# A change to a kernel

A Trainium2 kernel in raw Bass. Each change is traced through the code before it is run; then its result is given, and at the end why.

## The kernel

This version passes the check below. Parts that the changes do not touch are left out, as marked.

~~~python
from contextlib import ExitStack
import numpy as np
import concourse.bass as bass
from concourse import mybir
F32 = mybir.dt.float32
# ... lines 6 to 11 stand in the diff
AX = mybir.AxisListType
P = 128
TOKENS, DIM = 4096, 256
HEADS, HEAD_DIM = 16, 16
STRIP = 512
STRIPS = TOKENS // STRIP
BLOCKS = STRIP // P
DC = DIM // P
GROUP = 4
GROUPS = HEADS // GROUP
GCOL = 32
TERMS = ((0, 0), (0, 1), (1, 0), (1, 1), (0, 2), (2, 0))
TROWS = len(TERMS) * HEAD_DIM
MROWS = 3
SCALE = HEAD_DIM ** -0.5
STRIDE = 8
NSTR = TOKENS // STRIDE
# ... lines 29 to 36 left out
EXPERTS = 4
# ... lines 38 to 41 left out
        self.engine, self.sem, self.n = engine, sem, 0
    def then(self, instruction):
        instruction.then_inc(self.sem, 1)
        self.n += 1
    def settle(self):
        self.engine.wait_ge(self.sem, self.n)
# ... lines 48 to 52 left out
def products(pe, out_ap, left, right, chunks):
    pairs = [(l, r, c) for c in range(chunks) for l, r in ((0, 0), (0, 1), (1, 0))]
    for n, (l, r, c) in enumerate(pairs):
        m = pe.matmul(out_ap, left(l, c), right(r, c), start=(n == 0), stop=(n == len(pairs) - 1))
    return m
def _build(nc, ctx, d, out):
    pe, dve, act, pool, sp = nc.tensor, nc.vector, nc.scalar, nc.gpsimd, nc.sync
    def sem(name):
        return ctx.enter_context(nc.semaphore(name))
    def sbuf(stack, name, shape, dt=F32):
        return stack.enter_context(nc.sbuf_tensor(name, shape, dt))
# ... lines 64 to 71 left out
    psum = ctx.enter_context(nc.psum_tensor("psum", [P, 8, 512], F32))
    ident = sbuf(ctx, "ident", [P, P])
    ident_bf = sbuf(ctx, "ident_bf", [P, P], BF16)
    ident_h = sbuf(ctx, "ident_h", [P, P], F16)
    tri_key = sbuf(ctx, "tri_key", [P, P], BF16)
    tri_query = sbuf(ctx, "tri_query", [P, P], BF16)
    consts_in = sem("consts_in")
    chain, pool_chain = Chain(dve, sem("dve_chain")), Chain(pool, sem("pool_chain"))
    w = {}
    def matrix(stack, name, src, n_in, n_out, first=0):
        shape = [P, n_in // P, n_out - first]
        high, low = sbuf(stack, name + "_high", shape, F32R), sbuf(stack, name + "_low", shape, F32R)
        w[name] = (high, low)
        view = src[:, first:n_out].rearrange("(c p) n -> p c n", p=P)
        return [(view[:, c, :], high[:, c, :], low[:, c, :]) for c in range(n_in // P)]
# ... lines 87 to 90 left out
    def newton(ve, rs, t):
        chain.then(dve.tensor_tensor(t, rs, rs, ALU.mult))
        chain.settle()
        chain.then(dve.tensor_tensor(t, t, ve, ALU.mult))
        chain.settle()
        chain.then(dve.tensor_scalar(t, t, -0.5, 1.5, ALU.mult, ALU.add))
        chain.settle()
        return dve.tensor_tensor(rs, rs, t, ALU.mult)
    with ExitStack() as st1:
        weights_in, base_stored = sem("embed_weights_in"), [sem(f"base_stored{i}") for i in range(3)]
        stage_in = [sem(f"wqkv_in{i}") for i in range(DC)]
        x_in = [sem(f"x_in{i}") for i in range(3)]
        v_stored = [sem(f"v0_stored{i}") for i in range(2)]
        parts_stored = sem("parts0_stored")
        ones_set, based = sem("v0_ones_set"), sem("based")
# ... lines 106 to 113 stand in the diff
        gemm8_done, y_copied, summed = sem("gemm8_done"), sem("y_copied"), sem("base_summed")
        stage = [sbuf(st1, f"stage1_{i}", [P, 3 * DIM]) for i in range(DC)]
        bqkv = sbuf(st1, "bqkv0", [P, 3 * DIM])
        bqk_t = sbuf(st1, "bqk_t", [P, QK // P])
        bproj = sbuf(st1, "bproj0", [P, DIM])
# ... lines 119 to 143 left out
        def embed_sp():
            for tile, name in ((ident, "c_ident"), (ident_bf, "c_ident_bf"), (ident_h, "c_ident_h"),
                               (tri_key, "c_tri_key"), (tri_query, "c_tri_query")):
                sp.dma_start(tile[:], d[name]).then_inc(consts_in, 16)
            sp.dma_start(xs[0][:], rows_of(d["L0_attn_hidden_states"], 0)).then_inc(x_in[0], 16)
            for tile, src in ((bqkv[:], d["L0_attn_c_attn_b"].partition_broadcast(P)),
# ... lines 150 to 155 left out
                sp.dma_start(tile, src).then_inc(weights_in, 16)
# ... lines 157 to 159 left out
            for s in range(STRIPS):
# ... lines 161 to 170 left out
                for i, part in enumerate((p1, p2, p3)):
# ... lines 172 to 175 left out
        def embed_pe():
# ... lines 177 to 187 left out
            for s in range(STRIPS):
# ... lines 189 to 218 left out
                pe.wait_ge(quantised, s + 2)
# ... lines 220 to 226 left out
        def embed_act():
# ... lines 228 to 230 left out
            def high(s):
                act.wait_ge(turned, s + 1)
                if s >= 2:
                    act.wait_ge(v_done, 2 * (s - 1))
                    act.wait_ge(rounded, s)
                act.activation(xt[s % 2][0][:], pair(3 * s), ACT.Copy).then_inc(xt_high_set, 1)
            def square(n, width):
                act.wait_ge(rounded, n + 1)
                if n >= 1:
                    act.wait_ge(quantised, n)
                act.activation(q8_c[:, :, 0:width], q8_a[:, :, 0:width], ACT.Square).then_inc(squared, 1)
            def square_nans(n, width):
                act.wait_ge(marked, n + 1)
                act.activation(q8_c[:, :, 0:width], q8_c[:, :, 0:width], ACT.Square).then_inc(nan_squared, 1)
            root(0)
            high(0)
# ... lines 247 to 249 left out
            for s in range(STRIPS):
# ... lines 251 to 274 left out
                if s + 1 < STRIPS:
                    high(s + 1)
                for half in range(2):
# ... lines 278 to 280 left out
                    act.activation(ys[half][:].rearrange("p b n -> p (b n)"), psum[:, 6 + half, :], ACT.Copy,
                                   scale=product8[:, 0:1]).then_inc(y_copied, 1)
        def embed_dve():
            ve, sd, rs, t = (small[:, i, :] for i in range(4))
            def norm(s):
# ... lines 286 to 293 left out
                dve.tensor_scalar(ve, mv[:, :, 1], LN_EPS, None, ALU.add).then_inc(var_ready, 1)
# ... lines 295 to 306 left out
            def low(s):
                dve.wait_ge(xt_high_set, s + 1)
                dve.tensor_tensor(xt[s % 2][1][:], pair(3 * s), xt[s % 2][0][:].bitcast(F32), ALU.subtract).then_inc(xt_split, 1)
            def round_fp8(n, src, scale_column, width):
                a, b = q8_a[:, :, 0:width], q8_b[:, :, 0:width]
                chain.then(dve.tensor_scalar(a, src, recip[:, scale_column:scale_column + 1], None, ALU.mult))
# ... lines 313 to 315 left out
                chain.then(dve.tensor_scalar(b, b, 2.0 ** -6, 1.5 * 2.0 ** 20, ALU.max, ALU.mult))
                chain.settle()
                chain.then(dve.tensor_tensor(a, a, b, ALU.add))
                chain.settle()
                dve.tensor_tensor(a, a, b, ALU.subtract).then_inc(rounded, 1)
            def find_nans(n, width):
                c = q8_c[:, :, 0:width]
                dve.wait_ge(squared, n + 1)
                dve.tensor_scalar(c, c, FP8_FIRST_NAN ** 2, 3e38, ALU.is_ge, ALU.mult).then_inc(marked, 1)
            def write(n, width, out_tile):
                dve.wait_ge(rounded, n + 1)
                dve.wait_ge(nan_squared, n + 1)
                dve.scalar_tensor_tensor(out=out_tile, in0=q8_c[:, :, 0:width], scalar=0.0, in1=q8_a[:, :, 0:width],
                                         op0=ALU.mult, op1=ALU.add).then_inc(quantised, 1)
            def quantise(s):
                high, lo = xt[s % 2]
                dve.wait_ge(xt_split, s + 1)
                chain.then(dve.tensor_tensor(q8_x[:], high[:].bitcast(F32), lo[:].bitcast(F32), ALU.add))
                chain.settle()
                dve.wait_ge(quantised, s + 1)
                round_fp8(s + 1, q8_x[:], 0, STRIP)
            norm(0)
            low(0)
# ... lines 339 to 344 left out
            chain.then(dve.tensor_tensor(product8[:], scales[:, 0:1], scales[:, 1:2], ALU.mult))
# ... lines 346 to 352 left out
            for s in range(STRIPS):
                vt = ves[s % 2]
                for half in range(2):
# ... lines 356 to 358 left out
                    for i in range(2):
                        b = 2 * half + i
                        dve.tensor_tensor(
                            vt[:, b, :].rearrange("p (h n) -> p h n", n=GCOL)[:, :, 0:HEAD_DIM],
                            psum[:, 6 + half, i * DIM:(i + 1) * DIM].rearrange("p (h n) -> p h n", n=HEAD_DIM),
                            bqkv[:, QK:QK + DIM].rearrange("p (h n) -> p h n", n=HEAD_DIM), ALU.add).then_inc(v_biased, 1)
# ... lines 365 to 371 left out
                for half in range(2):
                    for i in range(2):
# ... lines 374 to 377 left out
                        m = dve.scalar_tensor_tensor(out=rest[:, f, :], in0=pair(3 * s + 1 + half)[:, i, :], scalar=bqk_t[:, f:f + 1],
                                                     in1=p1[:, f, :], op0=ALU.add, op1=ALU.subtract)
                    m.then_inc(rested, 1)
                if s + 1 < STRIPS:
                    low(s + 1)
                for half in range(2):
                    y = ys[half]
                    dve.wait_ge(y_copied, 2 * s + half + 1)
                    chain.then(dve.tensor_tensor(y[:], y[:], bias8[:].unsqueeze(1).broadcast_to([P, 2, DIM]), ALU.add))
# ... lines 387 to 389 left out
                    dve.tensor_tensor(x_half, x_half, y[:], ALU.add).then_inc(summed, 1)
                if s + 1 < STRIPS:
                    quantise(s + 1)
        def embed_pool():
            for tile in ves:
                pool.memset(tile[:], 1.0).then_inc(ones_set, 1)
            def base(s):
                pool.wait_ge(normed, s + 1)
                x = xs[s % 3]
                for b in range(BLOCKS):
                    m = pool.tensor_tensor(x[:, b, :], x[:, b, :], bproj[:], ALU.add)
# ... lines 401 to 422 left out
    def attend(jobs, stage, splits, past):
        sparse = jobs == (0,)
        groups = [(a, g) for a in jobs for g in range(GROUPS)]
        units = [(a, g, j if n % 2 == 0 else STRIPS - 1 - j) for n, (a, g) in enumerate(groups) for j in range(STRIPS)]
        sizes = [NSTR // P + 1 if sparse else BLOCKS * (j + 1) for _, _, j in units]
        ends = list(np.cumsum(sizes).tolist())
        total = ends[-1]
        def tiles_of(n):
            j = units[n][2]
            if sparse:
                return [("strided", h, b) for h in range(GROUP) for b in range(BLOCKS)] + [("local", 0, b) for b in range(BLOCKS)]
            return [(kc, h, b) for kc in range(j + 1) for h in range(GROUP) for b in range(BLOCKS)]
        def lead(n):
            if sparse:
                return sizes[0] + 2
            if n >= len(units) - STRIPS:
                return sizes[n] + 4
            return min(max(sizes) + 4, 10 + int((2 * BLOCKS * (ends[n] - sizes[n])) ** 0.5))
        order = []
        ahead = [(n, t) for n in range(len(units)) for t in tiles_of(n)]
        at = 0
        def emit_tiles(goal):
            nonlocal at
            while at < min(goal, len(ahead)):
# ... lines 447 to 451 left out
                of_unit = at - 4 * (ends[n] - sizes[n])
# ... lines 453 to 455 left out
                if at == 4 * ends[n]:
                    order.append(("negate", n, None))
                    if n == len(units) - 1:
                        order.append(("hand", n, None))
        for n in range(len(units)):
            emit_tiles(4 * (ends[n] - sizes[n] + lead(n)))
            emit_tiles(4 * ends[n] + 6)
            order.append(("unit", n, None))
            for c in range(sizes[n]):
                m = ends[n] - sizes[n] + c
# ... lines 466 to 477 left out
        order.append(("out", len(units) - 1, None))
# ... lines 479 to 481 left out
                side_at[kind, n, what] = len(side_at)
        with ExitStack() as st:
            keys_in, values_in, str_in = ([sem(f"{k}_{stage}_in{i}") for i in range(2)] for k in ("keys", "values", "strided"))
            first_keys_in = sem(f"first_keys_{stage}_in")
            masks_in, bias_set = sem(f"masks_{stage}_in"), sem(f"after_bias_{stage}_set")
# ... lines 487 to 492 stand in the diff
            probs = [sbuf(st, f"probs_{stage}_{i}", [P, 2, STRIP]) for i in range(6)]
            maxes = [sbuf(st, f"maxes_{stage}_{i}", [P, GROUP * BLOCKS, STRIPS]) for i in range(2)]
            neg = sbuf(st, f"neg_{stage}", [P, GROUP * BLOCKS])
            neg_rest = sbuf(st, f"neg_rest_{stage}", [P, GROUP * BLOCKS])
            neg_parts = [sbuf(st, f"neg_parts_{stage}_{i}", [P, 3, GROUP * BLOCKS], BF16) for i in range(2)]
            neg_rows = [sbuf(st, f"neg_rows_{stage}_{i}", [3 * GROUP * BLOCKS, P], BF16) for i in range(2)]
            outs = [sbuf(st, f"outs_{stage}_{i}", [P, STRIP]) for i in range(2)]
# ... lines 500 to 505 stand in the diff
                mask_k = sbuf(st, "mask_k", [P, 2 * P * STRIDE - STRIP], F16)
                after_bias = sbuf(st, "after_bias", [P, 1])
# ... lines 508 to 513 stand in the diff
                    if n >= 8:
                        sp.wait_ge(weighed, ends[n - 8])
                    for i, (part, _) in enumerate(TERMS):
                        src = parts_d[a][part][g * GROUP * HEAD_DIM:(g + 1) * GROUP * HEAD_DIM, j * STRIP:(j + 1) * STRIP]
                        sp.dma_start(queries[n % 8][i * HEAD_DIM:(i + 1) * HEAD_DIM, :, :],
                                     src.rearrange("(h e) t -> e h t", e=HEAD_DIM)).then_inc(queries_in[n % 8], 16)
                def load_keys(group, tokens, loaded):
                    a, g = groups[group]
                    for i, (_, part) in enumerate(TERMS):
                        src = parts_d[a][part][DIM + g * GROUP * HEAD_DIM:DIM + (g + 1) * GROUP * HEAD_DIM, tokens]
                        sp.dma_start(keys[group % 2][i * HEAD_DIM:(i + 1) * HEAD_DIM, :, tokens],
                                     src.rearrange("(h e) t -> e h t", e=HEAD_DIM)).then_inc(loaded, 16)
                def load_values(group):
                    a, g = groups[group]
                    sp.dma_start(values[group % 2][:], v_d[a][g].rearrange("(b p) n -> p b n", p=P)).then_inc(values_in[group % 2], 16)
                    if sparse:
                        sp.dma_start(str_values[group % 2][:], v_d[a][g].rearrange("(c p e) n -> p c e n", p=P, e=STRIDE)
                                     [:, :, STRIDE - 1, :]).then_inc(str_in[group % 2], 16)
                def load_split(i):
                    tiles, loaded, chunks = splits
                    src, high, _ = chunks[i]
                    if i >= 2:
                        sp.wait_ge(split_done, i - 1)
                    sp.dma_start(tiles[i % 2][:, 0:high.shape[1]], src).then_inc(loaded[i % 2], 16)
                for tile, name in masks:
                    sp.dma_start(tile[:], d[name]).then_inc(masks_in, 16)
                for tile in keys:
                    sp.dma_start(tile[TROWS:TROWS + MROWS, :, :], d["c_ones"]).then_inc(masks_in, 16)
                if sparse:
# ... lines 543 to 549 left out
                for kind, n, what in order:
                    if kind == "queries" and n < len(units):
# ... lines 552 to 554 left out
                    elif kind == "keys":
                        if n >= 2:
                            sp.wait_ge(weighed, ends[STRIPS * (n - 1) - 1])
                        load_keys(n, slice(0, TOKENS), keys_in[n % 2])
                        load_values(n)
                    elif kind == "hand":
                        sp.wait_ge(side_freed, side_at[kind, n, what] + 1)
                        sp.dma_start(queries[n % 8][TROWS:TROWS + MROWS, :, :].rearrange("s h (b p) -> s (h b) p", p=P),
                                     neg_rows[n % 2][:]).then_inc(queries_in[n % 8], 16)
                    elif kind == "out":
                        a, g, j = units[n]
                        sp.wait_ge(side_freed, side_at[kind, n, what] + 1)
                        cols = slice(g * GROUP * HEAD_DIM, (g + 1) * GROUP * HEAD_DIM)
                        sp.dma_start(rows_of(ao_d[a], j)[:, :, cols], aos[n % 2][:]).then_inc(ao_stored[n % 2], 16)
            def wait_keys(n):
                group = n // STRIPS
                if group == 0:
                    pe.wait_ge(first_keys_in, 96)
                    if not sparse and n >= 1:
                        pe.wait_ge(keys_in[0], 96)
                else:
                    pe.wait_ge(keys_in[group % 2], 96 * (group // 2 + (1 if group % 2 or not sparse else 0)))
            def attend_pe():
                pe.wait_ge(masks_in, 16 * (len(masks) + 2))
                for kind, n, what in order:
                    if kind not in ("tile", "hand", "out", "unit", "score", "weigh"):
                        continue
                    a, g, j = units[n]
                    k, q = keys[n // STRIPS % 2], queries[n % 8]
                    v = values[n // STRIPS % 2]
                    if kind in ("tile", "hand", "out"):
                        e = side_at[kind, n, what]
                        bank = psum[:, 5 + e % 3, :]
                        if e >= 3:
                            pe.wait_ge(side_freed, e - 2)
                    if kind == "tile":
                        kc, h, b = what
# ... lines 592 to 594 left out
                        if kc == "strided":
                            own = (BLOCKS * j + b) * P // STRIDE
                            pe.matmul(bank, q[0:TROWS, h, b * P:(b + 1) * P], k[0:TROWS, h, STRIDE - 1::STRIDE], start=True, stop=False)
                            m = pe.matmul(bank[:, own:own + P // STRIDE], ident_h[:], mask_q[:], start=False, stop=True)
                        elif kc == "local":
                            pe.matmul(bank, ident_h[:], tri0_q[:], start=True, stop=False)
                            for h in range(GROUP):
                                own = j * STRIP + b * P
                                m = pe.matmul(bank[:, h * P:(h + 1) * P], q[0:TROWS, h, b * P:(b + 1) * P],
                                              k[0:TROWS, h, own:own + P], start=False, stop=(h == GROUP - 1))
# ... lines 605 to 613 stand in the diff
                        pe.wait_ge(negated, past + n + 1)
                        pe.transpose(turned, neg_parts[n % 2][:].rearrange("p s n -> p (s n)"), ident_bf[:]).then_inc(side_filled, 1)
                    elif kind == "out":
                        pe.wait_ge(pv_copied, past + n + 1)
                        for b in range(BLOCKS):
                            m = pe.transpose(bank[:, b * P:(b + 1) * P], outs[n % 2][:, b * P:(b + 1) * P], ident[:])
# ... lines 620 to 622 left out
                    elif kind == "score":
                        m_at, c, h = what
                        i = 2 * m_at + h // 2
                        at2 = 2 * (i % 2)
                        if h % 2 == 0 and i >= 2:
# ... lines 628 to 639 stand in the diff
                            m = pe.matmul(full, k[:, h, c * P * STRIDE + STRIDE - 1:(c + 1) * P * STRIDE:STRIDE], q[:, h, :],
                                          start=True, stop=not partly)
                            if partly:
                                m = pe.matmul(full, ident_h[:], mask_k[:, before:before + STRIP], start=False, stop=True)
                        else:
                            pe.matmul(full, ident_h[:], tri0_k[:], start=True, stop=False)
                            for b in range(BLOCKS):
                                own = j * STRIP + b * P
                                m = pe.matmul(full[:, b * P:(b + 1) * P], k[:, h, own:own + P], q[:, h, b * P:(b + 1) * P],
# ... lines 649 to 651 left out
                    else:
                        m_at, c = what
                        if c == 0:
                            pe.wait_ge(values_in[n // STRIPS % 2], 16 * (n // STRIPS // 2 + 1))
                            if sparse:
                                pe.wait_ge(str_in[n // STRIPS % 2], 16 * (n // STRIPS // 2 + 1))
# ... lines 658 to 663 stand in the diff
                                own_rows = slice(h * GCOL, (h + 1) * GCOL)
                                if local:
                                    cols, vt = slice(b * P, (b + 1) * P), v[:, BLOCKS * j + b, own_rows]
                                elif sparse:
                                    cols, vt = slice(0, STRIP), str_values[n // STRIPS % 2][:, c, own_rows]
                                else:
                                    cols, vt = slice(max(0, c - BLOCKS * j) * P, STRIP), v[:, c, own_rows]
                                m = pe.matmul(psum[own_rows, 4, cols], vt, probs[(2 * m_at + h // 2) % 6][:, h % 2, cols],
                                              start=(c == 0), stop=(c == sizes[n] - 1 and b in (None, BLOCKS - 1)),
                                              skip_group_check=True)
                        m.then_inc(weighed, 1)
            def attend_act():
                if sparse:
                    act.wait_ge(bias_set, 1)
                for n, (a, g, j) in enumerate(units):
                    for c in range(sizes[n]):
                        m_at = ends[n] - sizes[n] + c
                        first_col = 0 if sparse else max(0, c - BLOCKS * j) * P
                        hidden = sparse and c < NSTR // P and j * STRIP - c * P * STRIDE <= -STRIP
                        extra = {"bias": after_bias[:, 0:1]} if hidden else {}
                        for half in range(2):
# ... lines 685 to 689 left out
                            act.activation(probs[i % 6][:, :, first_col:STRIP], psum[:, at2:at2 + 2, first_col:STRIP],
                                           ACT.Exp, scale=SCALE, **extra).then_inc(exp_done, 1)
                    act.wait_ge(weighed, ends[n])
                    if n >= 2:
                        act.wait_ge(side_filled, side_at["out", n - 2, None] + 1)
                    act.activation(outs[n % 2][:], psum[:, 4, :], ACT.Copy).then_inc(pv_copied, 1)
# ... lines 696 to 701 stand in the diff
                        a, g, j = units[n]
                        e = side_at[kind, n, what]
                        bank, mx = psum[:, 5 + e % 3, :], maxes[n % 2]
                        dve.wait_ge(side_filled, e + 1)
                        if kc == "strided":
                            after = (BLOCKS * j + b + 1) * P // STRIDE
                            m = dve.tensor_reduce(mx[:, h * BLOCKS + b, 0:1], bank[:, 0:after], AX.X, ALU.max)
                            if after < NSTR:
                                m = dve.tensor_reduce(mx[:, h * BLOCKS + b, 2:3], bank[:, after:NSTR], AX.X, ALU.max)
                            elif h == 0:
                                m = dve.memset(mx[:, b::BLOCKS, 2], -3e38)
                        elif kc == "local":
# ... lines 714 to 721 stand in the diff
                        mx, n3 = maxes[n % 2], neg_parts[n % 2]
                        dve.wait_ge(side_freed, side_at["tile", n, tiles_of(n)[-1]] + 1)
                        if n >= 2:
                            dve.wait_ge(side_filled, side_at["hand", n - 2, None] + 1)
                        if sparse:
                            chain.then(dve.tensor_scalar(mx[:, :, 2], mx[:, :, 2], NEG0, None, ALU.add))
                            chain.settle()
                        chain.then(dve.tensor_reduce(neg[:], mx[:, :, 0:3 if sparse else j + 1], AX.X, ALU.max, negate=True))
# ... lines 730 to 737 left out
                    elif kind == "hand":
# ... lines 739 to 742 left out
                        dve.tensor_copy(neg_rows[n % 2][:], psum[:, 5 + e % 3, :].bitcast(BF16)[0:3 * GROUP * BLOCKS, 0:P]).then_inc(side_freed, 1)
                    elif kind == "out":
                        e = side_at[kind, n, what]
                        bank, r = psum[:, 5 + e % 3, :], recips[n % 2]
                        dve.wait_ge(side_filled, e + 1)
                        turned = bank.rearrange("p (b h n) -> p b h n", b=BLOCKS, n=GCOL)
                        chain.then(dve.reciprocal(r[:], turned[:, :, :, HEAD_DIM]))
                        chain.settle()
                        if n >= 2:
                            dve.wait_ge(ao_stored[n % 2], 16 * ((past + n) // 2))
                        dve.tensor_tensor(aos[n % 2][:].rearrange("p b (h n) -> p b h n", h=GROUP), turned[:, :, :, 0:HEAD_DIM],
# ... lines 754 to 765 stand in the diff
            attend_dve()
            attend_pool()
            stage_end([(side_freed, len(side_at)), (side_filled, len(side_at)), (weighed, total), (pv_copied, past + len(units)),
                       (ao_stored[0], 16 * ((past + len(units)) // 2)), (ao_stored[1], 16 * ((past + len(units)) // 2)),
                       (split_done, len(splits[2]))])
    middle_early = ExitStack()
    stage3 = [sbuf(middle_early, f"stage3_{i}", [P, 3 * DIM]) for i in range(2)]
    attend((0,), "sparse", (stage3, [sem(f"stage3_in{i}") for i in range(2)], [
        chunk for name, src, n_out in (("wproj0", d["L0_attn_c_proj_w"], DIM), ("w_rotary", d["L1_attn_Wqkv"], 3 * DIM),
                                       ("w_moe_qkv", d["moe_qkv"], 3 * DIM))
        for chunk in matrix(middle_early, name, src, DIM, n_out)]), 0)
    with middle_early, ExitStack() as st3:
# ... lines 778 to 821 left out
        parts_at = {who: k for k, who in enumerate(parts_order)}
# ... lines 823 to 830 left out
        pair_at = {who: i for i, who in enumerate(pair_users)}
# ... lines 832 to 841 left out
        root_at = {who: i for i, who in enumerate(root_order)}
        def middle_sp():
# ... lines 844 to 868 left out
            for tile, src in ((n1[:], d["L1_ffn_n1_w"].partition_broadcast(P)),
# ... lines 870 to 872 left out
                sp.dma_start(tile, src).then_inc(weights_in, 16)
# ... lines 874 to 886 left out
        def middle_pe():
# ... lines 888 to 897 left out
            def turn(src, bank):
                for c in range(DC):
                    for b in range(BLOCKS):
                        m = pe.transpose(bank[:, c, b * P:(b + 1) * P], src[:, b, c * P:(c + 1) * P], ident[:])
# ... lines 902 to 1052 left out
        def middle_dve():
            def norm_scale(kind, s, which, var, eps):
                ve, sd, rs, t = (which[:, i, :] for i in range(4))
                dve.tensor_scalar(ve, var, eps, None, ALU.add).then_inc(var_ready, 1)
# ... lines 1057 to 1065 left out
            def residual(s):
                x, xn = xs[s % 2], xns[s % 2]
                dve.wait_ge(base_in[s % 2], 16 * (s // 2 + 1))
                for half in range(2):
                    dve.wait_ge(x1_done, 2 * s + half + 1)
                    x_half = x[:, 2 * half:2 * half + 2, :]
                    dve.tensor_tensor(x_half, x_half, psum[:, 6 + half, :].rearrange("p (b n) -> p b n", b=2), ALU.add).then_inc(x1_summed, 1)
# ... lines 1073 to 1106 left out
            def rotate(s):
                for b in range(BLOCKS):
# ... lines 1109 to 1113 left out
                    bank, t, r = psum[:, 4 + b % 2, :], sines[n % 2], rots[n % 2]
# ... lines 1115 to 1117 left out
                    for two in range(2):
                        dve.tensor_tensor(t4[:, :, :, two], q4[:, :, :, 1 - two],
                                          s4[:, :, two].unsqueeze(1).broadcast_to([P, 2 * HEADS, HEAD_DIM // 2]), ALU.mult).then_inc(turned_set, 1)
                    dve.tensor_tensor(r[:].rearrange("p (h n) -> p h n", n=HEAD_DIM), bank.rearrange("p (h n) -> p h n", n=HEAD_DIM),
                                      cos[:, blk, :].unsqueeze(1).broadcast_to([P, 2 * HEADS, HEAD_DIM]), ALU.mult).then_inc(rotated, 1)
            def sum_heads(s, b):
                n = BLOCKS * s + b
                dve.wait_ge(head_squared, n + 1)
                dve.tensor_reduce(hms[s % 2][:, b, :], squares[n % 2][:].rearrange("p (h n) -> p h n", n=HEAD_DIM), AX.X, ALU.add).then_inc(head_summed, 1)
            def scale_heads(s):
# ... lines 1128 to 1133 left out
                dve.tensor_tensor(q3, q3, rs.unsqueeze(2).broadcast_to([P, BLOCKS * 2 * HEADS, HEAD_DIM]), ALU.mult).then_inc(scaled, 1)
# ... lines 1135 to 1171 left out
        def middle_pool():
# ... lines 1173 to 1188 left out
            for s in range(STRIPS):
                for b in range(BLOCKS):
# ... lines 1191 to 1194 left out
                    pool.tensor_tensor(qkns[2 * s % 3][:, b, :], rots[n % 2][:], sines[n % 2][:], ALU.add).then_inc(rot_added, 1)
                for b in range(BLOCKS):
# ... lines 1197 to 1200 left out
                    pool.tensor_tensor(squares[n % 2][:], qkns[(2 * s + 1) % 3][:, b, :], qkns[(2 * s + 1) % 3][:, b, :], ALU.mult).then_inc(head_squared, 1)
# ... lines 1202 to 1226 left out
    for tile, src in ((wo[:], d["L1_ffn_wo"].rearrange("(c p) n -> p c n", p=P)[:, :, MASKED:DIM]),
                      (wp[:], d["L1_attn_Wproj"].rearrange("(c p) n -> p c n", p=P)),
                      (n2[:], d["L1_ffn_n2_w"].partition_broadcast(P)), (lower[:], d["c_lower"])):
        sp.dma_start(tile, src).then_inc(final_weights, 16)
# ... lines 1231 to 1233 left out
    with ExitStack() as st5:
# ... lines 1235 to 1261 left out
        for name, n_in, n_out, first_col in (
                ("e0_down", HID, DIM, MASKED), ("e2_l2", HID, HID, 0), ("e1_down", HID, DIM, MASKED), ("e3_down", DIM, DIM, 0),
                ("e2_l3", HID, HID, 0), ("e3_up", DIM, HID, 0), ("e2_l4", HID, DIM, MASKED), ("e3_out", HID, DIM, MASKED)):
# ... lines 1265 to 1292 left out
        def experts_sp():
# ... lines 1294 to 1307 left out
            for i, (src, high, _) in enumerate(late_chunks):
                if i >= 2:
                    sp.wait_ge(late_split, i - 1)
                sp.dma_start(stage5[i % 2][:, 0:high.shape[1]], src).then_inc(late_in[i % 2], 16)
# ... lines 1312 to 1318 left out
        def experts_pe():
# ... lines 1320 to 1356 left out
            def hidden(s, layer):
                name, source, n_in, n_out, _, gate = layers[layer]
                src = xft if source is None else hid_at(s, source)
# ... lines 1360 to 1363 left out
                for f in range(n_out):
                    for which, weight in enumerate((name, gate) if gate else (name,)):
# ... lines 1366 to 1375 left out
                        products(pe, h_bank(u), lambda l, c: w[weight][l][:, c, f * P:(f + 1) * P],
                                 lambda r, c: src[r][:, c, :], n_in).then_inc(h_done, 1)
# ... lines 1378 to 1453 left out
        def experts_dve():
# ... lines 1455 to 1457 left out
            def combine(s):
                xa = xas[s % 2]
                dve.wait_ge(xa_in[s % 2], 16 * (s // 2 + 1))
                for half in range(2):
# ... lines 1462 to 1464 left out
                    dve.tensor_tensor(kept, kept, o_bank(k)[:, 0:2 * KEPT].rearrange("p (b n) -> p b n", b=2), ALU.add).then_inc(o_freed, 1)
# ... lines 1466 to 1470 left out
                dve.tensor_scalar(ve, ms[:], RMS_EPS, None, ALU.add).then_inc(var_ready, 1)
# ... lines 1472 to 1485 left out
                for half in range(2):
# ... lines 1487 to 1489 left out
                    dve.tensor_tensor(x_half, x_half, o_bank(k).rearrange("p (b n) -> p b n", b=2), ALU.add).then_inc(o_freed, 1)
# ... lines 1491 to 1493 left out
                dve.tensor_tensor(xa[:], xa[:], x1[:], ALU.add).then_inc(summed, 1)
# ... lines 1495 to 1497 left out
            def router(s):
# ... lines 1499 to 1516 left out
                own = prob[:].unsqueeze(3).broadcast_to([P, BLOCKS, EXPERTS, EXPERTS])
# ... lines 1518 to 1540 left out
            def hidden(s, layer):
                name, _, _, n_out, _, gate = layers[layer]
                high, low = hid_at(s, layer)
# ... lines 1544 to 1557 left out
                for f in range(n_out):
# ... lines 1559 to 1561 left out
                    if gate:
                        u = per_h * s + first_h[layer] + 2 * f + 1
                        dve.wait_ge(h_done, u + 1)
                        dve.tensor_tensor(g[:], g[:], h_bank(u), ALU.mult).then_inc(gated, 1)
# ... lines 1566 to 1568 left out
                    dve.tensor_tensor(low[:, f, :], g[:], high[:, f, :].bitcast(F32), ALU.subtract).then_inc(hid_split, 1)
            def expert_out(s, e):
                xa = xas[s % 2]
                for b in range(BLOCKS):
# ... lines 1573 to 1579 left out
                    dve.scalar_tensor_tensor(out=kept, in0=o_bank(k)[:, 0:KEPT], scalar=wts[s % 2][:, b, e:e + 1],
                                             in1=kept, op0=ALU.mult, op1=ALU.add).then_inc(o_freed, 1)
# ... lines 1582 to 1603 left out
        def experts_pool():
            for i, (src, high, low) in enumerate(late_chunks):
# ... lines 1606 to 1609 left out
                pool.tensor_tensor(low, part, high.bitcast(F32), ALU.subtract).then_inc(late_split, 1)
# ... lines 1611 to 1623 left out
def shape_constants(bf16):
# ... lines 1625 to 1627 left out
    own = np.arange(P // STRIDE)[None, :]
# ... lines 1629 to 1671 left out
~~~

## The check

Each version is built for the chip and then run in the instruction-level simulator with its race detector on. The run must end, and the outputs must be finite and agree with the reference within bounds. A version can fail by a data race, a semaphore race, a deadlock, NaN or inf, wrong values, a read of memory that it has not written, or a refusal by the build. The simulator fills memory that was never written with NaN and refuses most reads of bytes that still belong to an earlier tile.

## Change 1, to the kernel above

~~~diff
--- before.py
+++ after.py
@@ -6,6 +6,7 @@
 BF16 = mybir.dt.bfloat16
 F16 = mybir.dt.float16
 U32 = mybir.dt.uint32
+I32 = mybir.dt.int32
 F32R = mybir.dt.float32r
 ALU = mybir.AluOpType
 ACT = mybir.ActivationFunctionType
@@ -106,8 +107,8 @@
         var_ready, rooted, normed = sem("var0_ready"), sem("rooted0"), sem("normed0")
         turned, xt_high_set, xt_split = sem("xn_turned"), sem("xt_high_set"), sem("xt_split")
         wqkv_split = sem("wqkv_split")
-        recip_ready, rounded, squared, marked, nan_squared, quantised = (
-            sem("fp8_scales_ready"), sem("fp8_rounded"), sem("fp8_squared"), sem("fp8_marked"), sem("fp8_nan_squared"), sem("fp8_quantised"))
+        rounded, squared, marked, nan_squared, quantised = (
+            sem("fp8_rounded"), sem("fp8_squared"), sem("fp8_marked"), sem("fp8_nan_squared"), sem("fp8_quantised"))
         qk_done, qk_copied, v_done, v_biased = sem("qk0_done"), sem("qk0_copied"), sem("v0_done"), sem("v0_biased")
         parts_turned, p1_set, rested, p2_set, p3_set = (
             sem("parts0_turned"), sem("p1_0_set"), sem("rested0"), sem("p2_0_set"), sem("p3_0_set"))
@@ -487,6 +488,7 @@
             side_filled, side_freed = sem(f"side_filled_{stage}"), sem(f"side_freed_{stage}")
             scored, exp_done, weighed = (sem(f"{k}_{stage}") for k in ("scored", "exp_done", "weighed"))
             split_done = sem(f"split_{stage}")
+            cut = None if sparse else sem("cut")
             keys = [sbuf(st, f"keys_{stage}_{i}", [TROWS + MROWS, GROUP, TOKENS], BF16) for i in range(2)]
             values = [sbuf(st, f"values_{stage}_{i}", [P, TOKENS // P, GROUP * GCOL]) for i in range(2)]
             queries = [sbuf(st, f"queries_{stage}_{i}", [TROWS + MROWS, GROUP, STRIP], BF16) for i in range(8)]
@@ -500,6 +502,10 @@
             recips = [sbuf(st, f"recips_{stage}_{i}", [P, BLOCKS, GROUP]) for i in range(2)]
             aos = [sbuf(st, f"aos_{stage}_{i}", [P, BLOCKS, GROUP * HEAD_DIM]) for i in range(2)]
             masks = []
+            if not sparse:
+                causal_add = sbuf(st, "causal_add", [P, STRIP])
+                causal_keep = sbuf(st, "causal_keep", [P, P], I32)
+                masked_scores = sbuf(st, "masked_scores", [P, STRIP])
             if sparse:
                 str_values = [sbuf(st, f"str_values_{i}", [P, NSTR // P, GROUP * GCOL]) for i in range(2)]
                 mask_q = sbuf(st, "mask_q", [P, P // STRIDE], F16)
@@ -508,6 +514,11 @@
                 tri0_q = sbuf(st, "tri0_q", [P, STRIP], F16)
                 tri0_k = sbuf(st, "tri0_k", [P, STRIP], F16)
                 masks = [(mask_q, "c_mask_q"), (mask_k, "c_mask_k"), (tri0_q, "c_tri0_q"), (tri0_k, "c_tri0_k")]
+            cut_at = {}
+            for n, (a, g, j) in enumerate(units):
+                for c in range(BLOCKS * j, sizes[n]):
+                    if not sparse:
+                        cut_at[n, c] = len(cut_at)
             def attend_sp():
                 def load_queries(n):
                     a, g, j = units[n]
@@ -605,9 +616,7 @@
                         else:
                             width = (b + 1) * P if kc == j else STRIP
                             m = pe.matmul(bank[:, 0:width], q[0:TROWS, h, b * P:(b + 1) * P],
-                                          k[0:TROWS, h, kc * STRIP:kc * STRIP + width], start=True, stop=kc != j)
-                            if kc == j:
-                                m = pe.matmul(bank[:, b * P:(b + 1) * P], ident_bf[:], tri_query[:], start=False, stop=True)
+                                          k[0:TROWS, h, kc * STRIP:kc * STRIP + width], start=True, stop=True)
                         m.then_inc(side_filled, 1)
                     elif kind == "hand":
                         turned = bank.bitcast(BF16)[0:3 * GROUP * BLOCKS, 0:P]
@@ -628,12 +637,9 @@
                             pe.wait_ge(exp_done, i - 1)
                         full = psum[:, at2 + h % 2, :]
                         if not sparse:
-                            diagonal = c >= BLOCKS * j
                             first_col = max(0, c - BLOCKS * j) * P
                             m = pe.matmul(full[:, first_col:STRIP], k[:, h, c * P:(c + 1) * P], q[:, h, first_col:STRIP],
-                                          start=True, stop=not diagonal)
-                            if diagonal:
-                                m = pe.matmul(full[:, first_col:first_col + P], ident_bf[:], tri_key[:], start=False, stop=True)
+                                          start=True, stop=True)
                         elif c < NSTR // P:
                             before = j * STRIP - c * P * STRIDE
                             partly = -STRIP < before < P * STRIDE
@@ -658,6 +664,8 @@
                             if n >= 1:
                                 pe.wait_ge(pv_copied, past + n)
                         pe.wait_ge(exp_done, 2 * m_at + 2)
+                        if (n, c) in cut_at:
+                            pe.wait_ge(cut, 2 * cut_at[n, c] + 2)
                         local = sparse and c == NSTR // P
                         for b in (range(BLOCKS) if local else (None,)):
                             for h in range(GROUP):
@@ -696,6 +704,12 @@
             def attend_dve():
                 if sparse:
                     dve.memset(after_bias[:], NEG0 * SCALE).then_inc(bias_set, 1)
+                else:
+                    chain.then(dve.memset(causal_add[:], 0.0))
+                    chain.settle()
+                    chain.then(dve.tensor_copy(causal_add[:, STRIP - P:STRIP], tri_query[:]))
+                    chain.settle()
+                    dve.tensor_scalar(causal_keep[:], tri_key[:], 0.0, 1.0, ALU.is_ge, ALU.mult).then_inc(bias_set, 1)
                 for kind, n, what in order:
                     if kind == "tile":
                         kc, h, b = what
@@ -714,8 +728,15 @@
                             m = dve.tensor_reduce(mx[:].rearrange("p (h b) s -> p h b s", b=BLOCKS)[:, :, b, 1],
                                                   bank.rearrange("p (h n) -> p h n", h=GROUP), AX.X, ALU.max)
                         else:
-                            width = (b + 1) * P if kc == j else STRIP
-                            m = dve.tensor_reduce(mx[:, h * BLOCKS + b, kc:kc + 1], bank[:, 0:width], AX.X, ALU.max)
+                            if kc == j:
+                                width = (b + 1) * P
+                                if e >= 1:
+                                    dve.wait_ge(side_freed, e)
+                                m = dve.tensor_tensor_reduce(out=masked_scores[:, 0:width], in0=bank[:, 0:width], in1=causal_add[:, STRIP - width:STRIP],
+                                                             scale=1.0, scalar=-3e38, op0=ALU.add, op1=ALU.max,
+                                                             accum_out=mx[:, h * BLOCKS + b, kc:kc + 1])
+                            else:
+                                m = dve.tensor_reduce(mx[:, h * BLOCKS + b, kc:kc + 1], bank, AX.X, ALU.max)
                         m.then_inc(side_freed, 1)
                     elif kind == "negate":
                         a, g, j = units[n]
@@ -754,12 +775,28 @@
                                           r[:].unsqueeze(3).broadcast_to([P, BLOCKS, GROUP, HEAD_DIM]), ALU.mult).then_inc(side_freed, 1)
             def attend_pool():
                 tiles, loaded, chunks = splits
-                for i, (src, high, low) in enumerate(chunks):
+                def split(i):
+                    src, high, low = chunks[i]
                     part = tiles[i % 2][:, 0:high.shape[1]]
                     pool.wait_ge(loaded[i % 2], 16 * (i // 2 + 1))
                     pool_chain.then(pool.tensor_copy(high, part))
                     pool_chain.settle()
                     pool.tensor_tensor(low, part, high.bitcast(F32), ALU.subtract).then_inc(split_done, 1)
+                def cut_off(n, c):
+                    first_col = (c - BLOCKS * units[n][2]) * P
+                    for half in range(2):
+                        i = 2 * (ends[n] - sizes[n] + c) + half
+                        own = probs[i % 6][:, :, first_col:first_col + P].bitcast(I32)
+                        pool.wait_ge(exp_done, i + 1)
+                        pool.tensor_tensor(own, own, causal_keep[:].unsqueeze(1).broadcast_to([P, 2, P]), ALU.mult).then_inc(cut, 1)
+                if not sparse:
+                    pool.wait_ge(bias_set, 1)
+                for n, (a, g, j) in enumerate(units):
+                    if n < len(chunks):
+                        split(n)
+                    for c in range(sizes[n]):
+                        if (n, c) in cut_at:
+                            cut_off(n, c)
             attend_sp()
             attend_pe()
             attend_act()
~~~

### Trace

1. The hunks in order.
- I32 is defined.
- `recip_ready` is dropped.
- Semaphore `cut` is added for the dense stage.
- Dense SBUF tiles `causal_add` [128,512] fp32, `causal_keep` [128,128] int32 and `masked_scores` [128,512] fp32 are added.
- `cut_at` numbers the diagonal chunks.
- PE loses the `tri_query` matmul on side banks 5-7 and the `tri_key` matmul on banks 0-3.
- PE "weigh" gains a wait on `cut`.
- DVE gains a constant preamble.
- The DVE diagonal reduce becomes `tensor_tensor_reduce`.
- Pool interleaves `split` with `cut_off` on `probs`.

2. Names. `recip_ready` appears on no other printed line. `bias_set` is created for either `stage`, so the dense preamble has it. `cut` is None only when sparse, and there `cut_at` stays empty, so no wait touches it. One semaphore leaves and one arrives, so the count is unchanged.

3. Space. Dense bytes per partition:
- keys 65536, values 32768, queries 32768, probs 24576
- maxes 1024, neg and neg_rest 128, neg_parts 192, neg_rows 512
- outs 4096, recips 128, aos 2048

That is 163776, and the new tiles add 2048+512+2048 = 4608, giving 168384. The sparse stage adds 9252 to the same base. The dense stage's split tiles and weights are left out, so the total cannot be formed. This stays a small open risk.

4. Mask layout for the maximum. The old code added `tri_query` at columns b*128 to (b+1)*128 of a tile with queries on partitions. Now `in1=causal_add[:, STRIP - width:STRIP]`. With b=0, width 128 gives columns 384:512, all `tri_query`. With b=3, width 512 gives 384 zeros, then `tri_query`. The triangle falls on the last 128 columns each time, as before. Op order is add, then max seeded with -3e38, giving the same maximum.

5. Operands of that instruction: `in0` in PSUM, `in1` in SBUF, so only one tensor input is from PSUM. Output is fp32 SBUF. All start at partition 0, so no quadrants differ. Whether the builder takes these keywords is not printed.

6. Is `masked_scores` overwritten unordered? One buffer serves every diagonal tile. Before each, `if e >= 1: dve.wait_ge(side_freed, e)`. Sides are numbered in `order`, and tile, hand and out each add 1 to `side_freed` from DVE in that order. At e=5 the wait needs five earlier sides complete. At e=0 nothing wrote before. Count e is reachable because those instructions precede on the same queue, so no self-deadlock arises.

7. `mx` is read by "negate" after `side_freed >= side_at[last tile]+1`. `m.then_inc(side_freed, 1)` sits on the new instruction, so the accumulator output is covered. Its bank is released to PE by the same increment.

8. Preamble. The memset and the copy overlap on columns 384:512; `chain.settle()` lies between them, and another follows the copy. `causal_keep` comes from `tri_key >= 0`, then times 1: zero entries give 1, negative give 0. It increments `bias_set`, and Pool does `pool.wait_ge(bias_set, 1)`. `tri_key` and `tri_query` were loaded under `consts_in` in the first stage; the DVE ordering passes through omitted waits and `stage_end`.

9. Mask layout for probabilities. Scores have keys on partitions; `ident_bf` times `tri_key` added `tri_key` as it stands at `first_col`. `cut_off` multiplies `probs[..., first_col:first_col+128]` by the same-shaped mask for both heads. Unit j=0: c=0..3 gives first_col 0, 128, 256, 384. Unit j=7: c=28..31 gives the same. PE reads only `cols` from first_col on, so the coverage is complete.

10. Ordering on `probs`. ACT writes slot i%6 and raises `exp_done` to i+1; Pool waits for i+1. Pool adds 1 to `cut` per half. PE waits for `2 * cut_at[n, c] + 2`: first chunk 2, unit 0 last chunk 8. Pool walks units and c in the order that numbered `cut_at`. ACT's reuse wait lies in omitted lines 685 to 689. If it is on `weighed`, it follows PE, which followed `cut`.

11. Could Pool cores read stale `causal_keep` or `own`? Each wait names the DVE or ACT producer. Two consecutive Pool cuts touch different slots, and the mask is never rewritten.

12. Unmasked exponentials: a masked score may exceed the row maximum, so exp can be large, or inf if the difference times 0.25 passes about 88. Does inf times 0 give NaN? The multiply works on int32 bits: 0x7F800000 times 0 is 0. Whether the check objects to a transient inf depends on input sizes not shown.

13. Exactness. The Trainium skill's GPSIMD page gives exact integer arithmetic for a 32-bit add only and says the ordinary elementwise path computes in fp32. Multiply by 1 may therefore round bits such as 0x3F000000 (about 1.06e9) to a multiple of 64, an error of up to 32 units in the last place, about 4e-6 relative. That is far smaller than typical bounds, though a routing near-tie could flip. Zero remains exact.

14. Deadlock through splits. Earlier Pool did all splits at once; now split(n) comes after the cuts of unit n-1. SP's load_split(i) waits for `split_done >= i-1`, so it can need cuts through unit i-3. Dense tile lead: at n=0 it is 10 chunks, reaching unit 1; at n=5, 60+31=91, reaching unit 6; at n=12, 284, reaching unit 14; at n=13, 300, reaching unit 17. If load_split(i) accompanies the tiles of unit i, early units need only unit n-2 finished, which closes. From n=13 a split beyond 16 would need unit 14 first and would block. The call site (lines 552 to 554) and the dense chunk count are left out. About 43 KB remain for the split weights, which suggests few chunks. Sparse has six chunks, 32 units and no cuts, so it is free.

15. Are all splits performed? `n < len(chunks)` needs chunks no more numerous than units. Sparse: 6 against 32. Dense has at least 32 units.

16. Removed matmuls: both groups now hold one matmul with start and stop true, so no partial sum is left. No wait went with them.

17. Weighing. No printed line yields a certain fault. The riskiest new access is Pool's in-place write of `probs`, closed by `pe.wait_ge(cut, 2 * cut_at[n, c] + 2)`. Remaining risks are the split cycle, rounding in the int32 multiply, and space. The forecast is a pass.

Verdict before the run: it passes the check (chance of passing: 70 in 100).

### Result

The version produced NaN or inf.

~~~text
NonfiniteError: dt.float32@psum_set:[[4096, 128], [1, 1024]]_acted has 76 nonfinite elements, 0.0579833984375%
~~~

## Trying a fix

Step 12 found it: 76 of 128 × 1024 elements of `attend_act`'s `Exp` over two banks, first_col 0, are nonfinite before `cut_off` masks them. Diagonal scores need a bound before `Exp`; DVE can supply it without returning `tri_key` to PE, and `bias_set` can count it.

~~~diff
--- before.py
+++ after.py
@@ -696,4 +696,6 @@
                             if i >= 6 and half == 0:
                                 act.wait_ge(weighed, m_at - 2)
+                            if (n, c) in cut_at:
+                                act.wait_ge(bias_set, 2 * cut_at[n, c] + half + 2)
                             act.activation(probs[i % 6][:, :, first_col:STRIP], psum[:, at2:at2 + 2, first_col:STRIP],
                                            ACT.Exp, scale=SCALE, **extra).then_inc(exp_done, 1)
@@ -774,4 +776,12 @@
                         dve.tensor_tensor(aos[n % 2][:].rearrange("p b (h n) -> p b h n", h=GROUP), turned[:, :, :, 0:HEAD_DIM],
                                           r[:].unsqueeze(3).broadcast_to([P, BLOCKS, GROUP, HEAD_DIM]), ALU.mult).then_inc(side_freed, 1)
+                    elif kind == "score" and (n, what[1]) in cut_at and what[2] % 2 == 1:
+                        m_at, c, h = what
+                        i = 2 * m_at + h // 2
+                        at2 = 2 * (i % 2)
+                        first_col = (c - BLOCKS * units[n][2]) * P
+                        own = psum[:, at2:at2 + 2, first_col:first_col + P]
+                        dve.wait_ge(scored, i + 1)
+                        dve.tensor_scalar(own, own, 256.0, None, ALU.min).then_inc(bias_set, 1)
             def attend_pool():
                 tiles, loaded, chunks = splits
~~~

A score capped at 256 gives at most exp(64), which is finite, and Pool still zeroes it; allowed scores lie near or below 0 and stay unchanged. No tile or semaphore is added. `bias_set` is 1 after the preamble, then rises once per diagonal half. The likely count of `scored`, one per pair, rests on omitted lines 649 to 651. Other risks are the new DVE wait inside `order` and the int32 rounding of step 13. Chance of passing: 77 in 100.

The patched version passed the check.

The run confirms that capping the diagonal scores before `Exp` removes the inf itself; the patch was not run on a chip. Pool already set the masked entries to 0 before PE read them, so if its multiply gives 0 for the bits of inf, the cap changes no output and only satisfies the check. The wait `dve.wait_ge(scored, i + 1)` guessed at left-out lines; the run reported no race or deadlock with it. Each diagonal exp now also waits for DVE's place in `order`. No printed place needs the same cap.

## Why change 1 failed

The check lists "NaN or inf" as a failure, with no exception for a value that is cleared later. Before the change, the `tri_key` matmul protected the exp.

On a chip, inf would probably be harmless: PE waits on `cut`, and Pool first multiplies the int32 bits by 0. The Trainium skill's GPSIMD page has ordinary elementwise work computed in fp32, where a finite integer times 0 is 0. On that reading only the checker objects (not run). On that reading the kept entries would still be rounded.

The trace in hindsight. Step 12 reached the place and computed the threshold of 88, but it made the check's view of a transient inf depend on "input sizes not shown". Those decide only whether an inf arises. That nothing bounds the masked entries any more can be read from the printed code: `causal_add` keeps future keys out of the maximum while the `tri_key` matmul is gone. Step 17 then omitted this risk from its list.

Step 14's "About 43 KB remain" subtracts only this stage's tiles from the usable space, ignoring `ident` and the other outer tiles, and clashes with step 3, where no total could be formed.

The patched version keeps the int32 multiply of step 13 and the interleaved splits of step 14. It passed, so in this check the multiply left the outputs within bounds and the splits did not block.

To carry over. When a causal mask moves from before an exp to after it, check whether the subtracted maximum still covers the masked entries. If it does not, the exp can overflow, and this check rejects inf even where a later instruction zeroes it.
